# A change to a kernel

A Trainium2 kernel in raw Bass. Each change is traced through the code before it is run; then its result is given, and at the end why.

## The kernel

This version passes the check below. Parts that the changes do not touch are left out, as marked.

~~~python
import concourse.bass as bass
from concourse import mybir
from contextlib import ExitStack
FP32 = mybir.dt.float32
FP32R = mybir.dt.float32r
BF16 = mybir.dt.bfloat16
I32 = mybir.dt.int32
U32 = mybir.dt.uint32
ALU = mybir.AluOpType
ACT = mybir.ActivationFunctionType
AX = mybir.AxisListType
EPS = 1e-5
P = 128
def build(nc, x, adj, nodemask, weight, w_ih, w_hh, b_ih, b_hh, gate_w, gate_b, w1, b1, w2, b2, gamma, beta, out):
    B, N, D = x.shape
    L = weight.shape[0]
    E, _, F = w1.shape
    K = 2
    C = N // P
    FC = F // P
    T = B * N
    S = 2
    G = B // S
    ST = S * L
# ... lines 25 to 31 stand in the diff
    SKIP = 1 << 20
    RING = 4
    LOADS = 8
    dispatched = nc.dram_tensor("dispatched", [E * REGION + P, ROW], FP32, kind="Internal").ap()
    result = nc.dram_tensor("result", [K * T, D], FP32, kind="Internal").ap()
    ctx = ExitStack()
    with ctx:
        def sb(name, shape, dt=FP32):
            return ctx.enter_context(nc.sbuf_tensor(name, shape, dt))
        def sem(name):
            return ctx.enter_context(nc.semaphore(name))
        ident = sb("ident", [P, P])
        lower = sb("lower", [P, P], BF16)
        ones = sb("ones", [P, P], BF16)
# ... lines 46 to 48 left out
        pad = sb("pad", [P, ROW])
# ... lines 50 to 65 left out
        base_e = sb("base_e", [P, E])
        adj_raw = [sb(f"adj_raw{s}", [P, C, N]) for s in range(S)]
        edges_all = sb("edges_all", [P, S * C * N], FP32R)
        edges = [edges_all[:, s * C * N:(s + 1) * C * N].rearrange("p (c n) -> p c n", c=C) for s in range(S)]
        h = [sb(f"h{s}", [P, N]) for s in range(S)]
        halves = sb("halves", [P, S, 4, N], FP32R)
        h_hi, h_lo = ([halves[:, s, i, :] for s in range(S)] for i in (0, 1))
        ht_hi, ht_lo = ([halves[:, s, i, :].rearrange("p (c d) -> p c d", c=C) for s in range(S)] for i in (2, 3))
        agg_hi = sb("agg_hi", [P, N], FP32R)
        agg_lo = sb("agg_lo", [P, N], FP32R)
        r_sb = sb("r_sb", [P, N])
        z_sb = sb("z_sb", [P, N])
        n_sb = sb("n_sb", [P, N])
        t_sb = sb("t_sb", [P, N])
        d_sb = sb("d_sb", [P, N])
# ... lines 81 to 87 left out
        payload = [sb(f"payload{s}", [P, C, K, ROW]) for s in range(S)]
        xfT = sb("xfT", [P, N])
# ... lines 90 to 94 left out
        both = sb("both", [P, C * E], BF16)
# ... lines 96 to 100 left out
        region_e = sb("region_e", [P, E])
        tile_at = sb("tile_at", [P, 2])
        tile_late = sb("tile_late", [P, 2])
        taken = sb("taken", [P, E + 1])
        open_e = sb("open_e", [P, E])
        passed_e = sb("passed_e", [P, E])
        count_i = sb("count_i", [P, E], I32)
        count_f = sb("count_f", [P, E])
        tiles_e = sb("tiles_e", [P, E])
        tile_end = sb("tile_end", [P, E])
        no_more = sb("no_more", [P, E])
        ended = sb("ended", [P, 2, E])
        ended_tiles = sb("ended_tiles", [P, 2, E])
        tile_expert = sb("tile_expert", [P, 2])
        tile_first = sb("tile_first", [P, 2])
        tile_row = sb("tile_row", [P, 2])
        clipped = sb("clipped", [P, 2, 2])
        tile_map = xn[0][0:1, :, :].rearrange("o c d -> o (c d)").bitcast(I32)
        MAP_ROWS = 2 * P
        assert EARLY <= P < TILES <= 2 * P
        pad_rows = sb("pad_rows", [1, E], I32)
        bias_raw = sb("bias_raw", [E, F + D])
        bias_hi = sb("bias_hi", [E, F + D], FP32R)
        bias_lo = bias_raw
        two_rows = sb("two_rows", [P, P], FP32R)
        b1_parts = edges_all
# ... lines 127 to 141 stand in the diff
        weight_raw = [r_sb[:, l * D:(l + 1) * D] for l in range(4)] + [z_sb[:, 0:D]]
        weightT = [n_sb[:, l * D:(l + 1) * D] for l in range(4)] + [z_sb[:, D:2 * D]]
        w_ih_raw = t_sb[:, 0:3 * D].rearrange("p (g e) -> p g e", g=3)
        w_hh_raw = xfT[:, 0:3 * D].rearrange("p (g e) -> p g e", g=3)
        w_ihT = d_sb[:, 0:3 * D]
        raw = [payload[0][:, :, :, :].rearrange("p c k r -> p (c k r)")[:, 0:1024],
               payload[1][:, :, :, :].rearrange("p c k r -> p (c k r)")[:, 0:1024]]
        bank = [ctx.enter_context(nc.psum_tensor(f"bank{i}", [P, 512], FP32)) for i in range(8)]
        ps_agg, ps_r, ps_z, ps_in, ps_hn, ps_t, ps_prep, ps_post = bank
        w2_flat = w2_parts[:, :, :, :].rearrange("p c i d -> p (c i d)")
        fused_bank = [ps_t, ps_in, ps_post, ps_r, ps_z]
        post_bank = [ps_post, ps_prep]
        ps_y = bank[0:RING]
        ps_up, ps_hid, ps_down, ps_xs = bank[0:2], bank[2:4], bank[4:6], bank[6:8]
# ... lines 156 to 190 left out
        mapping, mapped, map_done, map_ready = sem("mapping"), sem("mapped"), sem("map_done"), sem("map_ready")
        padded = sem("padded")
        pool_held = sem("pool_held")
        slot_loaded = [sem(f"slot_loaded{u}") for u in range(SLOTS)]
        xs_t_done, xs_hi_ready, xs_lo_ready, up_done, hid_ready = (sem(n) for n in ("xs_t_done", "xs_hi_ready", "xs_lo_ready", "up_done", "hid_ready"))
        hid_t_done, hid_hi_ready, hid_lo_ready, down_done, res_part, res_ready = (sem(n) for n in ("hid_t_done", "hid_hi_ready", "hid_lo_ready", "down_done", "res_part", "res_ready"))
        res_sent = [sem(f"res_sent{u}") for u in range(SLOTS)]
# ... lines 198 to 209 left out
            (3, "a"): ["logits 0"], (3, "b"): ["chosen 0"],
            (4, "a"): ["places 0"], (4, "b"): ["slots 0"],
            (5, "a"): ["logits 1"], (5, "b"): ["chosen 1"],
            (6, "a"): ["places 1"], (6, "b"): ["slots 1"],
            (7, "a"): ["prep_stats 1"], (7, "b"): ["edges 0"],
            (8, "a"): ["edges 1", "prep_moments 1"], (8, "b"): ["edges 2"],
            (9, "a"): ["x1"], (9, "b"): ["edges 3"]}
        POST_RSTD, PREP_RSTD = {1: 0, 2: 1}, {2: 0, 8: 1}
        POST_NORM, PREP_NORM = {1: 0, 2: 1}, {3: 0, 9: 1}
        POST_T, POST_GATE, POST_COUNT = {2: 0, 3: 1}, {3: 0, 4: 1}, {4: 0, 6: 1}
        POST_COPY, POST_WEIGHT = {2: 0, 3: 1}, {4: 0, 6: 1}
        SEND = {4: (0, 0), 5: (0, 1), 6: (1, 0), 7: (1, 1)}
        assert S == 2 and ST == 10
# ... lines 223 to 228 stand in the diff
                return w1.rearrange("e h f -> h e f")[:, half * 4:half * 4 + 4, :]
            return w2.rearrange("e (c p) d -> p (e c) d", p=P)[:, half * 8:half * 8 + 8, :]
        def before(g, k, first, last):
            if k == 0 and first:
                return None
            return g * ST + (k - 1), (k - 1) % S, (g if k else g - 1), (k - 1) % ST >= ST - S, not (last and k > 0)
        def expert_parts(i):
            half = i % (LOADS // 2)
            if i < LOADS // 2:
                return w1_hi[:, half * 1024:(half + 1) * 1024], w1_lo[:, half * 1024:(half + 1) * 1024]
            return tuple(w2_parts[:, half * 8:half * 8 + 8, part, :] for part in range(2))
        def raw_piece(i):
            return raw[i % 2] if i < LOADS // 2 else raw[i % 2].rearrange("p (a d) -> p a d", d=D)
        def groups(eng, step):
            for k in range(ST):
                step(0, k, True, False)
            with eng.Fori(1, G - 1) as g:
                for k in range(ST):
# ... lines 247 to 265 stand in the diff
                skip_runtime_bounds_check_because="sums of counts from 0 on that the shapes bound, or clipped to these bounds on the chip")
            return loaded
        def tile_values(eng, at, n, most):
            return map_values(eng, tile_map[0:1, bass.ds(at, n)], most)
        def batches(eng, unit):
            first, turns = RING + 1, (B - 3 - (RING + 1)) // RING
            for b in range(-3, first):
                unit(b, b)
            with eng.Fori(0, turns) as i:
                for q in range(RING):
                    unit(i * RING + (first + q), first + q)
            for b in range(first + turns * RING, B + 2):
                unit(b, b)
        @block.sync
        def _(sp):
            x_rows = x.rearrange("b (c p) d -> p (b c) d", p=P)
            sp.dma_start(x1[:, 0:S * C, :], x_rows[:, 0:S * C, :]).then_inc(loaded_x0, 16)
            sp.dma_start(r_sb[:, :].rearrange("p (l e) -> p l e", l=4), weight[0:4, :, :].rearrange("l d e -> d l e")).then_inc(loaded_weights, 16)
# ... lines 284 to 296 left out
            sp.dma_start(dispatched[E * REGION:E * REGION + P, :], pad[:, :]).then_inc(padded, 16)
            for dst, src in ((gate_b_sb, gate_b), (gamma_sb, gamma), (beta_sb, beta)):
                sp.dma_start(dst[:, :], src.rearrange("(a n) -> a n", a=1).to_broadcast([P, src.shape[0]])).then_inc(loaded_consts, 16)
# ... lines 300 to 308 left out
            for part, row in ((bias_hi[:, :].bitcast(FP32), 0), (bias_lo[:, :], 32)):
                for parts, at, width in ((b1_parts, 0, F), (b2_parts, F, D)):
                    sp.dma_start(parts[row:row + 1, :].bitcast(FP32).rearrange("o (e f) -> o e f", e=E), part[:, at:at + width]).then_inc(bias_placed, 16)
            def load_slots(i, reused):
                for u in range(SLOTS):
                    if reused:
                        sp.wait_ge(res_sent[u], i * 2 * 16)
                    for j, row in enumerate(tile_values(sp, i * (2 * SLOTS) + (2 * u + MAP_ROWS), 2, E * REGION)):
                        sp.dma_start(slot[u][:, j, :], dispatched[bass.ds(row, P), :]).then_inc(slot_loaded[u], 16)
            sp.wait_ge(map_ready, 1)
# ... lines 319 to 321 left out
            sp.wait_ge(map_ready, 2)
            for e in range(0, E, 2):
                for row in map_values(sp, pad_rows[0:1, e:e + 2], E * REGION - P):
                    sp.dma_start(dispatched[bass.ds(row, P), :], pad[:, :]).then_inc(padded, 16)
            with sp.Fori(1, EARLY // (2 * SLOTS)) as i:
                load_slots(i, True)
            sp.wait_ge(map_ready, 3)
# ... lines 329 to 331 left out
            with sp.Fori(EARLY // (2 * SLOTS), PAIRS // SLOTS) as i:
# ... lines 333 to 351 left out
        def _(pool):
            pool.memset(ident[:, :], 0.0).then_inc(consts_set, 1)
# ... lines 354 to 357 left out
            pool.affine_select(out=ident[:, :], in_=ident[:, :], compare_op=ALU.not_equal, fill=1.0, base=0,
# ... lines 359 to 363 left out
            pool.iota(base_e[:, :], [[REGION, E]], base=0, channel_multiplier=0, allow_small_or_imprecise_dtypes=True).then_inc(consts_set, 1)
            pool.iota(dest[:, :, :], [[P, B * C], [T, K]], base=0, channel_multiplier=1).then_inc(consts_set, 1)
            pool.iota(region_e[:, :], [[REGION, E]], base=0, channel_multiplier=0, allow_small_or_imprecise_dtypes=True).then_inc(consts_set, 1)
            pool.iota(tile_at[:, :], [[P, 2]], base=0, channel_multiplier=1, allow_small_or_imprecise_dtypes=True).then_inc(consts_set, 1)
            pool.iota(tile_late[:, :], [[P, 2]], base=-EARLY, channel_multiplier=1, allow_small_or_imprecise_dtypes=True).then_inc(consts_set, 1)
            pool.memset(no_more[:, :], 0.0).then_inc(consts_set, 1)
# ... lines 370 to 376 left out
            def rstd_of(i, summed, norm, powered, ready):
# ... lines 378 to 380 left out
                pool.tensor_tensor(norm[:, :, 0], norm[:, :, 0], norm[:, :, 1], ALU.mult).then_inc(ready, 1)
            def low_part(s, i):
                pool.wait_ge(h_hi_ready, i + 1)
                pool.tensor_tensor(h_lo[s], h[s][:, :], h_hi[s].bitcast(FP32), ALU.subtract).then_inc(h_lo_ready, 1)
# ... lines 385 to 388 left out
            def send_rows(g, s, half):
# ... lines 390 to 393 left out
                for c in range(half * C // 2, (half + 1) * C // 2):
                    for k in range(K):
                        pool.indirect_dma_start(
                            out=dispatched[:, :],
                            out_offset=bass.IndirectOffsetOnAxis(ap=slots[s][:, c * K + k:c * K + k + 1], axis=0),
                            in_=payload[s][:, c, k, :], in_offset=None).then_inc(row_sent[s], 16)
            def split_lo(i):
                hi, lo = expert_parts(i)
                pool.wait_ge(expert_hi_ready, i + 1)
                pool.tensor_tensor(lo, raw_piece(i), hi.bitcast(FP32), ALU.subtract).then_inc(experts_split, 1)
            def step(g, k, first, last):
# ... lines 405 to 416 left out
                if first and k == LOADS:
# ... lines 418 to 420 left out
                    pool.tensor_tensor(bias_raw[:, :], bias_raw[:, :], bias_hi[:, :].bitcast(FP32), ALU.subtract).then_inc(bias_split, 1)
# ... lines 422 to 427 left out
                low_part(s, s)
            groups(pool, step)
            pool.wait_ge(z_done, G * ST)
            pool.wait_ge(bias_split, 1)
            pool.memset(b1_parts[:, :].bitcast(FP32), 0.0).then_inc(bias_zeroed, 1)
            sent(G - 1)
            for s in range(S):
                rstd2_of(G - 1, s)
            pool.memset(b2_parts.bitcast(FP32), 0.0).then_inc(bias_zeroed, 1)
            for s in range(S):
                for half in range(2):
                    send_rows(G - 1, s, half)
            def hold(n, static):
# ... lines 441 to 447 stand in the diff
                pool.wait_ge(res_ready, p + 1)
                hold(p, static)
                for j in range(2):
                    pool.indirect_dma_start(
                        out=result[:, :], out_offset=bass.IndirectOffsetOnAxis(ap=slot[u][:, j, D + 1:D + 2].bitcast(U32), axis=0),
                        in_=res[u][:, j, :], in_offset=None, bounds_check=K * T - 1, oob_is_err=False).then_inc(res_sent[u], 16)
            pairs(pool, send_results)
            for u in range(SLOTS):
                pool.wait_ge(res_sent[u], PAIRS // SLOTS * 2 * 16)
            pool.sem_inc(results_in, 1)
            def norms(b, static):
                if 0 <= static < B:
                    rstd_of(b, norm3_ready, norm3[static % RING], power3_ready, rstd3_ready)
                if 0 <= static + 1 < B:
                    q = (static + 1) % RING
                    pool.tensor_tensor(x_beta[q], x1[:, bass.ds((b + 1) * C, C), :], beta_sb[:, None, :].to_broadcast([P, C, D]), ALU.add).then_inc(x_beta_ready, 1)
            batches(pool, norms)
        @block.tensor
        def _(pe):
# ... lines 467 to 474 left out
            pe.transpose(ps_agg[:, 0:nrow], rows[:, :], ident[0:nrow, 0:nrow]).then_inc(w_transposed, 1)
            pe.wait_ge(loaded_weights, 64)
            for i in range(3):
                pe.transpose(ps_in[:, i * D:(i + 1) * D], w_ih_raw[:, i, :], ident[:, :])
                last = pe.transpose(ps_hn[:, i * D:(i + 1) * D], w_hh_raw[:, i, :], ident[:, :])
            for l in range(L):
                last = pe.transpose((ps_r if l < 4 else ps_z)[:, (l % 4) * D:(l % 4 + 1) * D], weight_raw[l], ident[:, :])
# ... lines 482 to 500 left out
            def transpose_h(previous, half):
                st, s = previous[:2]
                pe.wait_ge(h_ready, st * 2 + half + 1)
                for c in range(half * C // 2, (half + 1) * C // 2):
                    last = pe.transpose(ps_t[:, c * P:(c + 1) * P], h[s][:, c * P:(c + 1) * P], ident[:, :])
                if half:
                    last.then_inc(t_done, 1)
            def transpose_prepared(g, s):
                pe.wait_ge(xn_ready, post_index(g, s) + 1)
                for c in range(C):
                    last = pe.transpose(ps_prep[:, c * P:(c + 1) * P], xn[s][:, c, :], ident[:, :])
                last.then_inc(prep_t_done, 1)
            def transpose_post(g, s):
                i = post_index(g, s)
                pe.wait_ge(payload_ready, i + 1)
                for c in range(C):
                    last = pe.transpose(post_bank[s][:, c * P:(c + 1) * P], payload[s][:, c, 0, 0:D], ident[:, :])
                last.then_inc(post_t_done, 1)
            def gate(g, s):
                i = post_index(g, s)
                pe.wait_ge(xfT_ready, i + 1)
                for c in range(C):
                    last = pe.matmul(post_bank[s][:, c * E:(c + 1) * E], lhsT=xfT[:, c * P:(c + 1) * P], rhs=gate_w_sb[:, :], start=True, stop=True)
# ... lines 524 to 533 left out
            def step(g, k, first, last):
# ... lines 535 to 541 left out
                if previous:
# ... lines 543 to 545 left out
                    elif k == 0:
# ... lines 547 to 562 left out
                if not (last and k == ST - 1):
                    if k == ST - 1:
                        pe.wait_ge(edges_ready[0], g + 2)
                    elif k + 1 < S:
# ... lines 567 to 585 left out
            for s in range(S):
                transpose_post(G - 1, s)
                if s:
                    count(G - 1, s - 1)
                gate(G - 1, s)
                if s == 0:
                    pe.wait_ge(mapped, 1)
                    for i in range(2):
                        last = pe.matmul(ps_agg[0:1, i * EARLY:(i + 1) * EARLY], lhsT=clipped[:, i, 0:1], rhs=ident[:, 0:EARLY], start=True, stop=True)
                    last.then_inc(map_done, 1)
            count(G - 1, S - 1)
            pe.wait_ge(map_ready, 2)
            pe.wait_ge(bias_placed, 4 * 16)
            pe.wait_ge(experts_split, LOADS)
            near = {}
            def load_experts(p, static):
                low, high = max(static - 2, 0), min(static + 2, PAIRS)
# ... lines 603 to 614 stand in the diff
                        pe.wait_ge(hid_ready, p - 1)
                    for j in range(2):
                        o = ps_up[q][:, j * F:(j + 1) * F]
                        hi, lo = (xs[q][:, j * P:(j + 1) * P] for xs in (xs_hi, xs_lo))
                        pe.matmul(o, lhsT=two_rows[:, :], rhs=b1_parts[:, bass.ds(e_up[j] * F, F)], start=True, stop=False)
                        pe.matmul(o, lhsT=lo, rhs=w1_hi[:, bass.ds(e_up[j] * F, F)], start=False, stop=False)
                        pe.matmul(o, lhsT=hi, rhs=w1_lo[:, bass.ds(e_up[j] * F, F)], start=False, stop=False)
                        last = pe.matmul(o, lhsT=hi, rhs=w1_hi[:, bass.ds(e_up[j] * F, F)], start=False, stop=True)
                    last.then_inc(up_done, 1)
                if hidden:
                    r = 1 - q
                    pe.wait_ge(hid_ready, p)
                    if static >= 3:
                        pe.wait_ge(hid_lo_ready, p - 2)
                    for j in range(2):
                        for c in range(FC):
                            last = pe.transpose(ps_hid[r][:, (j * FC + c) * P:(j * FC + c + 1) * P], hid[r][:, j, c * P:(c + 1) * P], ident[:, :])
# ... lines 632 to 638 stand in the diff
                        last = pe.transpose(ps_xs[q][:, j * P:(j + 1) * P], slot[u][:, j, 0:D], ident[:, :])
                    last.then_inc(xs_t_done, 1)
                if down:
                    pe.wait_ge(hid_lo_ready, p - 1)
                    if static >= 4:
                        pe.wait_ge(res_ready, p - 3)
                    for j in range(2):
                        o = ps_down[q][:, j * 2 * D:(j + 1) * 2 * D]
                        pe.matmul(o[:, 0:D], lhsT=two_rows[:, :], rhs=b2_parts[:, bass.ds(e_down[j] * D, D)], start=True, stop=False, skip_group_check=True)
                        for c in range(FC):
                            hi, lo = (x[q][:, (j * FC + c) * P:(j * FC + c + 1) * P] for x in (hid_hi, hid_lo))
                            at = e_down[j] * (FC * 2 * D) + c * 2 * D
# ... lines 651 to 665 stand in the diff
                    pe.wait_ge(loaded_y[q], (b - q) * (32 // RING) + 32)
                    if static >= RING:
                        pe.wait_ge(yn_ready, b + 1 - RING)
                    pe.matmul(ps_y[q][:, :], lhsT=ident[:, :], rhs=y0[q], start=True, stop=False)
                    pe.matmul(ps_y[q][:, :], lhsT=ident[:, :], rhs=y1[q], start=False, stop=False)
                    pe.wait_ge(xf_ready, b + 1)
                    pe.matmul(ps_y[q][:, :], lhsT=ident[:, :], rhs=xf[q], start=False, stop=True).then_inc(y_ready, 1)
            batches(pe, add_up)
        @block.scalar
        def _(act):
            def copy(o, i):
                return act.activation(o, i, ACT.Copy)
            act.dma_start(rows[0:3, :], b_ih.rearrange("(g f) -> g f", f=D)).then_inc(loaded_rows, 16)
            act.dma_start(rows[3:6, :], b_hh.rearrange("(g f) -> g f", f=D)).then_inc(loaded_rows, 16)
# ... lines 680 to 697 left out
            def post_norm(g, s):
                i = post_index(g, s)
                act.wait_ge(rstd2_ready, i + 1)
                normalised(lambda c: payload[s][:, c, :, 0:D],
                           lambda c: x1[:, bass.ds(i * C + c, 1), :].to_broadcast([P, K, D]), norm2[s]).then_inc(payload_ready, 1)
            def post_copy(g, s):
                i = post_index(g, s)
                act.wait_ge(post_t_done, i + 1)
                copy(xfT[:, :], post_bank[s][:, :]).then_inc(xfT_ready, 1)
            def gate_weights(g, s):
                i = post_index(g, s)
                act.wait_ge(both_ready, i + 1)
                act.activation(payload[s][:, :, :, D], margin[s][:, :, :], ACT.Sigmoid).then_inc(gate_weight_ready, 1)
            def step(g, k, first, last):
# ... lines 712 to 715 left out
                act.activation(r_sb[:, :], ps_r[:, :], ACT.Sigmoid, bias=bias_rz[:, 0:1]).then_inc(r_ready, 1)
                previous = before(g, k, first, last)
                if previous:
# ... lines 719 to 723 left out
                    elif followed:
# ... lines 725 to 727 left out
                act.activation(z_sb[:, :], ps_z[:, :], ACT.Sigmoid, bias=bias_rz[:, 1:2]).then_inc(z_ready, 1)
                act.wait_ge(pre_n_ready, st + 1)
                for i in range(2):
                    half = slice(i * N // 2, (i + 1) * N // 2)
                    act.activation(n_sb[:, half], t_sb[:, half], ACT.Tanh, bias=cols[:, 2:3]).then_inc(n_ready, 1)
# ... lines 733 to 748 left out
            copy(w_hh_hi[:, :], ps_hn[:, 0:3 * D]).then_inc(w_hi_ready, 1)
            prep_norm(0, 1)
            prepared(0, 0, 0)
            for l in range(L):
                act.wait_ge(w_fused, l + 1)
                copy(w_fused_hi[:, l, :], fused_bank[l][:, 0:3 * D]).then_inc(w_hi_ready, 1)
                if l == 1:
                    prepared(0, 1, 1)
            act.wait_ge(bias_ready, 1)
            split_agg(0)
            groups(act, step)
            for s in range(S):
                post_norm(G - 1, s)
# ... lines 762 to 768 stand in the diff
                    if static >= 2:
                        act.wait_ge(hid_t_done, p - 1)
                    act.activation(hid[q], ps_up[q][:, :].rearrange("p (j f) -> p j f", j=2), ACT.Relu).then_inc(hid_ready, 1)
                if 0 <= static - 1 < PAIRS:
                    r = 1 - q
                    act.wait_ge(hid_t_done, p)
                    if static >= 3:
                        act.wait_ge(down_done, p - 2)
                    copy(hid_hi[r], ps_hid[r][:, :]).then_inc(hid_hi_ready, 1)
                if 0 <= static + 2 < PAIRS:
                    act.wait_ge(xs_t_done, p + 3)
                    copy(xs_hi[q], ps_xs[q][:, 0:2 * P]).then_inc(xs_hi_ready, 1)
            pairs(act, unit)
            def norms(b, static):
                if 0 <= static + 1 < B:
# ... lines 784 to 786 left out
                    for c in range(C):
                        i = (b + 1) * C + c
                        last = act.activation(xf[q][:, c * D:(c + 1) * D], x1[:, bass.ds(i, 1), :], ACT.Identity,
# ... lines 790 to 799 left out
        def _(dve):
# ... lines 801 to 806 left out
            def moments(stat, norm, stat_ready, aggr_ready, ready, i):
# ... lines 808 to 813 left out
                v.tensor_scalar(norm[:, :, 0], norm[:, :, 0], -1.0, None, ALU.mult)
                v.tensor_scalar(norm[:, :, 1], norm[:, :, 1], EPS, None, ALU.add).then_inc(ready, 1)
# ... lines 816 to 826 left out
            def prepared(g, s, i):
                v.wait_ge(ht_hi_ready, i + 1)
                v.tensor_tensor(ht_lo[s], xn[s][:, :, :], ht_hi[s].bitcast(FP32), ALU.subtract).then_inc(ht_lo_ready, 1)
            def split_agg(st):
                v.wait_ge(agg_hi_ready, st + 1)
                v.tensor_tensor(agg_lo[:, :], ps_agg[:, :], agg_hi[:, :].bitcast(FP32), ALU.subtract).then_inc(agg_lo_ready, 1)
            def post_x1(g, s):
                i = post_index(g, s)
                v.wait_ge(t_done, g * ST + ST - S + s + 1)
                for c in range(C):
                    b = i * C + c
                    last = v.scalar_tensor_tensor(x1[:, bass.ds(b, 1), :], ps_t[:, c * P:(c + 1) * P], cols[:, bass.ds(6 + b, 1)],
                                                  x1[:, bass.ds(b, 1), :], ALU.mult, ALU.add)
                last.then_inc(x1_ready, 1)
            def post_dest(g, s):
                i = post_index(g, s)
                v.wait_ge(payload_ready, i + 1)
                v.tensor_copy(payload[s][:, :, :, D + 1].bitcast(I32), dest[:, bass.ds(i * C, C), :])
                v.tensor_copy(norm2_all[:, bass.ds(i * C, C), :], norm2[s][:, :, :])
            def post_gate(g, s, part):
                i = post_index(g, s)
                done = [ROUTE_STARTS[part]]
                def chain(ins, then_max=False):
                    done[0] += 1
                    ins.then_inc(route, 1)
                    v.wait_ge(route, i * ROUTE_STEPS + done[0])
                    if then_max:
                        v.memset(held[:, :], 0.0)
                if part == 0:
                    v.wait_ge(logits_done, i + 1)
                    chain(v.tensor_tensor(logits[:, :, :], post_bank[s][:, 0:C * E].rearrange("p (c e) -> p c e", c=C),
                                          gate_b_sb[:, None, :].to_broadcast([P, C, E]), ALU.add), True)
                    for c in range(C):
                        last = v.max(top[:, c, :], logits[:, c, :])
                    chain(last, True)
                elif part == 1:
                    v.tensor_tensor(margin[s][:, :, 0], top[:, :, 0], top[:, :, 1], ALU.subtract)
                    v.tensor_tensor(margin[s][:, :, 1], top[:, :, 1], top[:, :, 0], ALU.subtract)
                    for c in range(C):
                        last = v.max_index(top_at[:, c, :], top[:, c, :], logits[:, c, :])
                    chain(last)
                    chain(v.tensor_copy(chosen[:, :, :], top_at[:, :, 0:K]))
                    chain(v.tensor_tensor(onehot[:, :, :, :], iota_e[:, None, None, :].to_broadcast([P, C, K, E]),
                                          chosen[:, :, :, None].to_broadcast([P, C, K, E]), ALU.is_equal))
                    v.tensor_tensor(both[:, :].rearrange("p (c e) -> p c e", c=C), onehot[:, :, 0, :], onehot[:, :, 1, :], ALU.add).then_inc(both_ready, 1)
                elif part == 2:
                    v.wait_ge(prefix_done, i + 1)
                    chain(v.tensor_tensor(place[:, :, :], post_bank[s][:, 0:C * E].rearrange("p (c e) -> p c e", c=C),
                                          base_e[:, None, :].to_broadcast([P, C, E]), ALU.add))
                    chain(v.tensor_tensor(base_e[:, :], post_bank[s][:, C * E:(C + 1) * E], base_e[:, :], ALU.add))
                    for k in range(K):
                        last = v.tensor_tensor(picked[:, :, k, :], onehot[:, :, k, :], place[:, :, :], ALU.mult)
                    chain(last, True)
                else:
                    chain(v.tensor_reduce(slots_f[:, :, :], picked[:, :, :, :], AX.X, ALU.add))
                    v.tensor_copy(slots[s][:, :].rearrange("p (c k) -> p c k", c=C), slots_f[:, :, :]).then_inc(slots_ready, 1)
                assert done[0] == (*ROUTE_STARTS[1:], ROUTE_STEPS)[part]
            def extras(g, k, at, first, last):
                for work in VECTOR_WORK.get((k, at), []):
# ... lines 886 to 890 left out
                    elif name == "edges":
# ... lines 892 to 899 left out
                    elif name.startswith("prep"):
                        if not last:
                            (prep_stats if name == "prep_stats" else prep_moments)(g + 1, n)
                    elif not first:
# ... lines 904 to 909 left out
                if last and k == ST - 1 and at == "b":
# ... lines 911 to 913 left out
            def step(g, k, first, last):
                st = g * ST + k
                s = k % S
                halves_of = [slice(i * N // 2, (i + 1) * N // 2) for i in range(2)]
                v.wait_ge(r_ready, st + 1)
                v.scalar_tensor_tensor(t_sb[:, :], ps_hn[:, :], cols[:, 5:6], r_sb[:, :], ALU.add, ALU.mult).then_inc(rh_done, 1)
# ... lines 920 to 924 left out
                if previous:
                    pst, ps, pg, last_layer, followed = previous
                    if not last_layer:
                        v.wait_ge(ht_hi_ready, pst + 3)
                        v.tensor_tensor(ht_lo[ps], ps_t[:, :].rearrange("p (c d) -> p c d", c=C), ht_hi[ps].bitcast(FP32), ALU.subtract).then_inc(ht_lo_ready, 1)
                    elif followed:
# ... lines 931 to 933 left out
                v.tensor_tensor(t_sb[:, :], ps_in[:, :], t_sb[:, :], ALU.add).then_inc(pre_n_ready, 1)
                extras(g, k, "a", first, last)
                for i, half in enumerate(halves_of):
                    v.wait_ge(n_ready, st * 2 + i + 1)
                    v.tensor_tensor(d_sb[:, half], h[s][:, half], n_sb[:, half], ALU.subtract).then_inc(d_ready, 1)
                if not (last and k == ST - 1):
                    split_agg(st + 1)
                for i, half in enumerate(halves_of):
                    v.wait_ge(d_ready, st * 2 + i + 1)
                    v.tensor_tensor(d_sb[:, half], d_sb[:, half], z_sb[:, half], ALU.mult).then_inc(zd_ready, 1)
                for i, half in enumerate(halves_of):
                    v.wait_ge(zd_ready, st * 2 + i + 1)
                    v.tensor_tensor(h[s][:, half], n_sb[:, half], d_sb[:, half], ALU.add).then_inc(h_ready, 1)
# ... lines 947 to 955 left out
            v.tensor_copy(n_sb[:, :], ps_r[:, :]).then_inc(w_copied, 1)
            v.tensor_copy(weightT[4], ps_z[:, 0:D]).then_inc(w_copied, 1)
            v.wait_ge(bias_ready, 1)
            v.tensor_tensor(bias_rz[:, :], cols[:, 0:2], cols[:, 3:5], ALU.add).then_inc(w_copied, 1)
            v.wait_ge(w_hi_ready, 1)
            v.tensor_tensor(w_hh_lo[:, :], ps_hn[:, 0:3 * D], w_hh_hi[:, :].bitcast(FP32), ALU.subtract).then_inc(w_lo_ready, 1)
            v.wait_ge(loaded_adj[0], 16)
            make_edges(0, 0, slice(0, C)).then_inc(edges_ready[0], 1)
            prepared(0, 0, 0)
            for l in range(L):
                v.wait_ge(w_hi_ready, l + 2)
                v.tensor_tensor(w_fused_lo[:, l, :], fused_bank[l][:, 0:3 * D], w_fused_hi[:, l, :].bitcast(FP32), ALU.subtract).then_inc(w_lo_ready, 1)
                if l == 1:
                    prepared(0, 1, 1)
                if l == 2:
                    v.wait_ge(loaded_adj[1], 16)
                    make_edges(0, 1, slice(0, C)).then_inc(edges_ready[1], 1)
            split_agg(0)
            groups(v, step)
# ... lines 975 to 1017 stand in the diff
                if s == 0:
                    v.wait_ge(map_done, 1)
                    v.tensor_copy(tile_map[:, 0:EARLY], ps_agg[0:1, 0:EARLY])
                    v.tensor_copy(tile_map[:, MAP_ROWS:MAP_ROWS + EARLY], ps_agg[0:1, EARLY:2 * EARLY]).then_inc(map_ready, 1)
                for part in range(1, len(PARTS)):
# ... lines 1023 to 1030 stand in the diff
                    v.tensor_tensor(hid_lo[r], ps_hid[r][:, :], hid_hi[r].bitcast(FP32), ALU.subtract).then_inc(hid_lo_ready, 1)
                if 0 <= static + 2 < PAIRS:
                    v.wait_ge(xs_hi_ready, p + 3)
                    v.tensor_tensor(xs_lo[q], ps_xs[q][:, 0:2 * P], xs_hi[q].bitcast(FP32), ALU.subtract).then_inc(xs_lo_ready, 1)
                if 0 <= static - 2 < PAIRS:
                    u = (static - 2) % SLOTS
                    v.wait_ge(down_done, p - 1)
                    down = ps_down[q][:, :].rearrange("p (j i d) -> p j i d", j=2, i=2)
                    for j in range(2):
                        v.tensor_scalar(res[u][:, j, :], down[:, j, 0, :], slot[u][:, j, D:D + 1], None, ALU.mult).then_inc(res_part, 1)
                    for j in range(2):
# ... lines 1042 to 1048 stand in the diff
                if before:
                    v.wait_ge(yn_ready, b - 1)
                    v.tensor_tensor(final[r], final[r], gamma_sb[:, None, :].to_broadcast([P, C, D]), ALU.mult).then_inc(scaled_ready, 1)
                if now:
                    v.wait_ge(y_ready, b + 1)
                    v.memset(held[:, :], 0.0)
                    for c in range(C):
                        last = v.bn_stats(stat2[:, c, :], ps_y[q][:, c * D:(c + 1) * D])
                    last.then_inc(y_stats, 1)
                    v.wait_ge(y_stats, b + 1)
                    v.memset(held[:, :], 0.0)
                    for c in range(C):
                        last = v.bn_aggr(norm3[q][:, c, :], stat2[:, c, :])
                    last.then_inc(y_aggr, 1)
                if before:
                    v.wait_ge(scaled_ready, b - 1)
                    v.wait_ge(x_beta_ready, b - 1)
                    v.tensor_tensor(final[r], final[r], x_beta[r], ALU.add).then_inc(final_ready, 1)
                if now:
                    v.wait_ge(y_aggr, b + 1)
                    v.tensor_scalar(norm3[q][:, :, 0], norm3[q][:, :, 0], -1.0, None, ALU.mult)
                    v.tensor_scalar(norm3[q][:, :, 1], norm3[q][:, :, 1], EPS, None, ALU.add).then_inc(norm3_ready, 1)
# ... lines 1071 to 1088 left out
~~~

## The check

Each version is built for the chip and then run in the instruction-level simulator with its race detector on. The run must end, and the outputs must be finite and agree with the reference within bounds. A version can fail by a data race, a semaphore race, a deadlock, NaN or inf, wrong values, a read of memory that it has not written, or a refusal by the build. The simulator fills memory that was never written with NaN and refuses most reads of bytes that still belong to an earlier tile. The race detector takes semaphore waits and drains, with what follows from them, as order. Queue order serves between TensorE's matmuls and transposes, except in the row-tile case below; on another engine it does not order a compute instruction's write after an earlier compute instruction's read, whatever the distance. It also counts as data races, when nothing orders them, two engines on one PSUM bank and 32-partition quadrant, reads included; two matmuls from different row tiles of one tiling mode into one bank and quadrant; and two Pool instructions in which different Q7 cores both read or both write the same 16 partitions, the cores being counted from each operand's start partition. A wait on an engine's compute instruction covers its earlier compute instructions. Most reads of SBUF or PSUM bytes last written under another tensor's name are refused, padding included.

## Change 1, to the kernel above

~~~diff
--- before.py
+++ after.py
@@ -25,7 +25,7 @@
     ROW = D + 2
     REGION = T + P
     TILES = (K * T + E * (P - 1)) // P
-    SLOTS = 8
+    SLOTS = 12
     TILES += -TILES % (2 * SLOTS)
     PAIRS = TILES // 2
     EARLY = (K * (B - S) * N - E * (P - 1)) // P // (2 * SLOTS) * (2 * SLOTS)
@@ -127,15 +127,16 @@
         b2_parts = halves[:, 0, :, :].rearrange("p i n -> p (i n)")
         assert E * F == S * C * N and E * D == 4 * N
         room = [adj_raw[q][:, 1:4, :].rearrange("p c n -> p (c n)") for q in range(2)]
-        out_room = [r_sb, z_sb, n_sb, t_sb]
-        slot = [room[u % 2][:, u // 2 * 2 * ROW:(u // 2 + 1) * 2 * ROW].rearrange("p (j r) -> p j r", j=2) for u in range(SLOTS)]
+        out_room = [r_sb, z_sb, n_sb, t_sb, xfT, d_sb]
+        slot = [room[u % 2][:, u // 2 * 2 * ROW:(u // 2 + 1) * 2 * ROW].rearrange("p (j r) -> p j r", j=2) for u in range(SLOTS - 2)]
+        slot += [h[q][:, 0:2 * ROW].rearrange("p (j r) -> p j r", j=2) for q in range(2)]
         res = [out_room[u // 2][:, u % 2 * 2 * D:(u % 2 + 1) * 2 * D].rearrange("p (j d) -> p j d", j=2) for u in range(SLOTS)]
         hid = [adj_raw[q][:, 0, :].rearrange("p (j f) -> p j f", j=2) for q in range(2)]
         xs_hi, xs_lo = ([halves[:, 1, i, q * 2 * P:(q + 1) * 2 * P] for q in range(2)] for i in (0, 1))
         hid_hi = [halves[:, 1, 2, :], agg_hi[:, :]]
         hid_lo = [halves[:, 1, 3, :], agg_lo[:, :]]
         y0, y1 = ([edges_all[:, (k * 4 + q) * N:(k * 4 + q + 1) * N].bitcast(FP32) for q in range(RING)] for k in range(K))
-        xf = [h[0][:, :], h[1][:, :], xfT[:, :], d_sb[:, :]]
+        xf = [payload[q][:, :, :, :].rearrange("p c k r -> p (c k r)")[:, i * N:(i + 1) * N] for q in range(2) for i in range(2)]
         x_beta = [adj_raw[0][:, q, :].rearrange("p (c d) -> p c d", c=C) for q in range(RING)]
         final = [adj_raw[1][:, q, :].rearrange("p (c d) -> p c d", c=C) for q in range(RING)]
         norm3 = [sb(f"norm3{q}", [P, C, 2]) for q in range(RING)]
@@ -223,6 +224,7 @@
         CONSTS = 16
         ROUTE_STARTS = (0, 2, 5, 8)
         ROUTE_STEPS = 9
+        LATE_MAP = 8
         def w_piece(i):
             half = i % (LOADS // 2)
             if i < LOADS // 2:
@@ -247,19 +249,14 @@
                     step(g, k, False, False)
             for k in range(ST):
                 step(G - 1, k, False, True)
-        def pairs(eng, unit, late_map=None):
+        def pairs(eng, unit):
             for p in range(-2, SLOTS):
-                unit(p, p)
-            if late_map:
-                late_map()
+                unit(p, p, 0)
             with eng.Fori(1, PAIRS // SLOTS - 1) as i:
                 for u in range(SLOTS):
-                    unit(i * SLOTS + u, SLOTS + u)
+                    unit(i * SLOTS + u, SLOTS + u, i)
             for p in range(PAIRS - SLOTS, PAIRS + 2):
-                unit(p, p)
-        def loads_until(p, static):
-            u = static % SLOTS
-            return (p - u) * (2 * 16 // SLOTS) + 2 * 16
+                unit(p, p, PAIRS // SLOTS - 1)
         def map_values(eng, values, most):
             _, loaded = nc.values_load_multi_w_load_instructions(
                 values, engines=[eng.engine], min_val=0, max_val=most, bass_reorder=False,
@@ -441,7 +438,7 @@
                 if static:
                     pool.wait_ge(pool_held, n)
                 pool.tensor_tensor(held_pool[:, :], exponent[:, 0:1], exponent[:, 0:1], ALU.add).then_inc(pool_held, 1)
-            def send_results(p, static):
+            def send_results(p, static, turn):
                 if not 0 <= static < PAIRS:
                     return
                 u = static % SLOTS
@@ -603,12 +600,19 @@
                 values = tile_values(pe, p * 2 + 2 * (low - static), 2 * (high - low), E - 1)
                 near.clear()
                 near.update({low + n: values[2 * n:2 * n + 2] for n in range(high - low)})
-            def unit(p, static):
+            def unit(p, static, turn):
                 q = static % 2
                 up, hidden, down, rows_in = (0 <= static + ahead < PAIRS for ahead in (0, -1, -2, 2))
                 if static >= 0 and static % 2 == 0:
                     load_experts(p, static)
                 e_up, e_down = near.get(static), near.get(static - 2)
+                if static == LATE_MAP + 1:
+                    pe.wait_ge(mapped, 2)
+                    for i in range(2):
+                        at = 2 * P + i * (TILES - EARLY)
+                        pe.matmul(bank[7][0:1, at:at + P - EARLY], lhsT=clipped[:, i, 0:1], rhs=ident[:, EARLY:P], start=True, stop=True)
+                        last = pe.matmul(bank[7][0:1, at + P - EARLY:at + TILES - EARLY], lhsT=clipped[:, i, 1:2], rhs=ident[:, 0:TILES - P], start=True, stop=True)
+                    last.then_inc(map_done, 1)
                 if up:
                     pe.wait_ge(xs_lo_ready, p + 1)
                     if static >= 2:
@@ -632,7 +636,11 @@
                     last.then_inc(hid_t_done, 1)
                 if rows_in:
                     u = (static + 2) % SLOTS
-                    pe.wait_ge(slot_loaded[u], loads_until(p + 2, static + 2))
+                    if static == LATE_MAP + 1:
+                        pe.wait_ge(map_ready, 3)
+                    if static >= 0:
+                        turn += (static % SLOTS + 2) // SLOTS
+                    pe.wait_ge(slot_loaded[u], turn * (2 * 16) + 2 * 16)
                     if static >= 0:
                         pe.wait_ge(xs_lo_ready, p + 1)
                     for j in range(2):
@@ -651,15 +659,7 @@
                             last = pe.matmul(o, lhsT=hi, rhs=w2_flat[:, bass.ds(at, 2 * D)], start=False, stop=(c == FC - 1), skip_group_check=True)
                             last = pe.matmul(o[:, 0:D], lhsT=lo, rhs=w2_flat[:, bass.ds(at, D)], start=False, stop=(c == FC - 1), skip_group_check=True)
                     last.then_inc(down_done, 1)
-            def late_map():
-                pe.wait_ge(mapped, 2)
-                for i in range(2):
-                    at = 2 * P + i * (TILES - EARLY)
-                    pe.matmul(bank[7][0:1, at:at + P - EARLY], lhsT=clipped[:, i, 0:1], rhs=ident[:, EARLY:P], start=True, stop=True)
-                    last = pe.matmul(bank[7][0:1, at + P - EARLY:at + TILES - EARLY], lhsT=clipped[:, i, 1:2], rhs=ident[:, 0:TILES - P], start=True, stop=True)
-                last.then_inc(map_done, 1)
-                pe.wait_ge(map_ready, 3)
-            pairs(pe, unit, late_map)
+            pairs(pe, unit)
             def add_up(b, static):
                 if 0 <= static < B:
                     q = static % RING
@@ -762,7 +762,7 @@
                 post_copy(G - 1, s)
             for s in range(S):
                 gate_weights(G - 1, s)
-            def unit(p, static):
+            def unit(p, static, turn):
                 q = static % 2
                 if 0 <= static < PAIRS:
                     act.wait_ge(up_done, p + 1)
@@ -975,43 +975,44 @@
             post_x1(G - 1, S - 1)
             post_stats(G - 1, S - 1)
             post_moments(G - 1, S - 1)
+            MAP_PARTS = 4
             steps = [0]
             def chain(ins):
                 steps[0] += 1
                 ins.then_inc(mapping, 1)
                 v.wait_ge(mapping, steps[0])
-            def map_tiles(late):
+            def map_tiles(late, part):
                 at = tile_late if late else tile_at
-                chain(v.tensor_tensor(count_f[:, :], base_e[:, :], region_e[:, :], ALU.subtract))
-                chain(v.tensor_scalar(count_i[:, :], count_f[:, :], float(P - 1 if late else 0), None, ALU.add))
-                chain(v.tensor_scalar(count_i[:, :], count_i[:, :], 7, None, ALU.arith_shift_right))
-                chain(v.tensor_copy(tiles_e[:, :], count_i[:, :]))
-                v.tensor_tensor(passed_e[:, :], tiles_e[:, :], taken[:, 1:E + 1], ALU.subtract)
-                chain(v.tensor_tensor(open_e[:, :], tiles_e[:, :], taken[:, 0:E], ALU.subtract))
-                chain(v.tensor_tensor_scan(tile_end[:, :], open_e[:, :], no_more[:, :], 0.0, ALU.add, ALU.add))
-                chain(v.tensor_tensor(ended[:, :, :], tile_end[:, None, :].to_broadcast([P, 2, E]), at[:, :, None].to_broadcast([P, 2, E]), ALU.is_le))
-                v.tensor_reduce(tile_expert[:, :], ended[:, :, :], AX.X, ALU.add)
-                chain(v.tensor_tensor(ended_tiles[:, :, :], ended[:, :, :], passed_e[:, None, :].to_broadcast([P, 2, E]), ALU.mult))
-                chain(v.tensor_reduce(tile_first[:, :], ended_tiles[:, :, :], AX.X, ALU.add))
-                chain(v.tensor_tensor(tile_first[:, :], at[:, :], tile_first[:, :], ALU.subtract))
-                chain(v.tensor_tensor(tile_first[:, :], tile_first[:, :], taken[:, 0:1].to_broadcast([P, 2]), ALU.add))
-                chain(v.tensor_scalar(tile_first[:, :], tile_first[:, :], float(P), None, ALU.mult))
-                chain(v.scalar_tensor_tensor(tile_row[:, :], tile_expert[:, :], float(REGION), tile_first[:, :], ALU.mult, ALU.add))
-                v.tensor_scalar(clipped[:, 1, :], tile_row[:, :], float(E * REGION), None, ALU.min)
-                v.tensor_scalar(clipped[:, 0, :], tile_expert[:, :], float(E - 1), None, ALU.min).then_inc(mapped, 1)
-                if not late:
-                    chain(v.tensor_tensor(count_f[:, :], tiles_e[:, :], tile_end[:, :], ALU.subtract))
-                    chain(v.tensor_scalar(count_f[:, :], count_f[:, :], float(EARLY), None, ALU.add))
-                    chain(v.tensor_scalar(count_f[:, :], count_f[:, :], 0.0, None, ALU.max))
-                    chain(v.tensor_tensor(taken[:, 0:E], count_f[:, :], tiles_e[:, :], ALU.min))
-            def late_map():
-                map_tiles(True)
-                v.wait_ge(map_done, 2)
-                new = TILES - EARLY
-                v.tensor_copy(tile_map[:, EARLY:TILES], bank[7][0:1, 2 * P:2 * P + new])
-                v.tensor_copy(tile_map[:, MAP_ROWS + EARLY:MAP_ROWS + TILES], bank[7][0:1, 2 * P + new:2 * P + 2 * new]).then_inc(map_ready, 1)
+                if part == 0:
+                    chain(v.tensor_tensor(count_f[:, :], base_e[:, :], region_e[:, :], ALU.subtract))
+                    chain(v.tensor_scalar(count_i[:, :], count_f[:, :], float(P - 1 if late else 0), None, ALU.add))
+                    chain(v.tensor_scalar(count_i[:, :], count_i[:, :], 7, None, ALU.arith_shift_right))
+                    chain(v.tensor_copy(tiles_e[:, :], count_i[:, :]))
+                elif part == 1:
+                    v.tensor_tensor(passed_e[:, :], tiles_e[:, :], taken[:, 1:E + 1], ALU.subtract)
+                    chain(v.tensor_tensor(open_e[:, :], tiles_e[:, :], taken[:, 0:E], ALU.subtract))
+                    chain(v.tensor_tensor_scan(tile_end[:, :], open_e[:, :], no_more[:, :], 0.0, ALU.add, ALU.add))
+                    chain(v.tensor_tensor(ended[:, :, :], tile_end[:, None, :].to_broadcast([P, 2, E]), at[:, :, None].to_broadcast([P, 2, E]), ALU.is_le))
+                elif part == 2:
+                    v.tensor_reduce(tile_expert[:, :], ended[:, :, :], AX.X, ALU.add)
+                    chain(v.tensor_tensor(ended_tiles[:, :, :], ended[:, :, :], passed_e[:, None, :].to_broadcast([P, 2, E]), ALU.mult))
+                    chain(v.tensor_reduce(tile_first[:, :], ended_tiles[:, :, :], AX.X, ALU.add))
+                    chain(v.tensor_tensor(tile_first[:, :], at[:, :], tile_first[:, :], ALU.subtract))
+                    chain(v.tensor_tensor(tile_first[:, :], tile_first[:, :], taken[:, 0:1].to_broadcast([P, 2]), ALU.add))
+                else:
+                    chain(v.tensor_scalar(tile_first[:, :], tile_first[:, :], float(P), None, ALU.mult))
+                    chain(v.scalar_tensor_tensor(tile_row[:, :], tile_expert[:, :], float(REGION), tile_first[:, :], ALU.mult, ALU.add))
+                    v.tensor_scalar(clipped[:, 1, :], tile_row[:, :], float(E * REGION), None, ALU.min)
+                    v.tensor_scalar(clipped[:, 0, :], tile_expert[:, :], float(E - 1), None, ALU.min).then_inc(mapped, 1)
+            def take_early():
+                chain(v.tensor_tensor(count_f[:, :], tiles_e[:, :], tile_end[:, :], ALU.subtract))
+                chain(v.tensor_scalar(count_f[:, :], count_f[:, :], float(EARLY), None, ALU.add))
+                chain(v.tensor_scalar(count_f[:, :], count_f[:, :], 0.0, None, ALU.max))
+                chain(v.tensor_tensor(taken[:, 0:E], count_f[:, :], tiles_e[:, :], ALU.min))
             chain(v.memset(taken[:, :], 0.0))
-            map_tiles(False)
+            for part in range(MAP_PARTS):
+                map_tiles(False, part)
+            take_early()
             for s in range(S):
                 post_dest(G - 1, s)
                 post_gate(G - 1, s, 0)
@@ -1023,8 +1024,15 @@
                     post_gate(G - 1, s, part)
             v.wait_ge(slots_ready, B)
             v.tensor_copy(pad_rows[:, :], base_e[0:1, :]).then_inc(map_ready, 1)
-            def unit(p, static):
+            def unit(p, static, turn):
                 q = static % 2
+                if 0 <= LATE_MAP - static <= MAP_PARTS and static != LATE_MAP:
+                    map_tiles(True, MAP_PARTS - (LATE_MAP - static))
+                if static == LATE_MAP + 1:
+                    v.wait_ge(map_done, 2)
+                    new = TILES - EARLY
+                    v.tensor_copy(tile_map[:, EARLY:TILES], bank[7][0:1, 2 * P:2 * P + new])
+                    v.tensor_copy(tile_map[:, MAP_ROWS + EARLY:MAP_ROWS + TILES], bank[7][0:1, 2 * P + new:2 * P + 2 * new]).then_inc(map_ready, 1)
                 if 0 <= static - 1 < PAIRS:
                     r = 1 - q
                     v.wait_ge(hid_hi_ready, p)
@@ -1042,7 +1050,7 @@
                         v.wait_ge(res_part, (p - 2) * 2 + j + 1)
                         last = v.scalar_tensor_tensor(res[u][:, j, :], down[:, j, 1, :], slot[u][:, j, D:D + 1], res[u][:, j, :], ALU.mult, ALU.add)
                     last.then_inc(res_ready, 1)
-            pairs(v, unit, late_map)
+            pairs(v, unit)
             def finish(b, static):
                 now, before = 0 <= static < B, 0 <= static - 2 < B
                 q, r = static % RING, (static - 2) % RING
~~~

### Trace

1. Hunks in diff order.
- `SLOTS` goes from 8 to 12. This touches `TILES`, `PAIRS`, `EARLY`, `slot_loaded` and `res_sent`.
- `out_room` gains `xfT` and `d_sb`. Slots 10 and 11 lie in `h[0]` and `h[1]`. `xf` moves into `payload`.
- `LATE_MAP = 8` is new.
- `pairs` passes `turn`; the `late_map` hook and `loads_until` are removed.
- `send_results` takes `turn`.
- PE `unit`: the late-map matmuls into `bank[7]` run at static 9, waiting on `mapped` 2 and incrementing `map_done`.
- PE `rows_in`: `map_ready` 3 wait at static 9; the `slot_loaded` count comes from `turn`.
- PE `late_map` is removed.
- ACT `unit` takes `turn`.
- DVE `map_tiles` is split into four parts; `take_early` is separated.
- DVE `unit`: map parts at statics 4 to 7; copy out of `bank[7]` at static 9.
- DVE `pairs` loses the hook.

2. Shapes. Banks of 512 and `bank[:, c*P]` for C chunks suggest N=512, C=4, D=128. `E*D == 4*N` gives E=16, and `E*F == S*C*N` = 4096 gives F=256. ROW=130. B is not printed. `EARLY <= 128 < TILES <= 256` bounds it. For B=16: T=8192, TILES=(16384+2032)//128=143, rounded to 144 for both 16 and 24. EARLY=(14336−2032)//128=96, which is a multiple of 16 and of 24. PAIRS=72, and 72//12=6. B=20 would give TILES 175→192 and EARLY 120, also inside the assert; B=16 is used below. The assert holds: 96 ≤ 128 < 144.

3. Room. Slots 0 to 9 use `u//2` up to 4, ending at column 5·260=1300 of the 3·512=1536 in `room`. Slots 10 and 11 take 260 of 512 columns of `h`. `res[11]` is `d_sb[:, 256:512]`. `xf` takes columns 0 to 1024 of C·K·ROW=1040. All views stay in bounds and under their own tensor names. No SBUF is added. Eight semaphores are added; the total cannot be formed from the printed lines.

4. Static matching. In the loop `static` runs 12 to 23, and in the tail 60 to 73. Thus `static == 9` and statics 4 to 7 occur only in the unrolled head, once each. The part index is 4−(8−static), giving 0,1,2,3 at statics 4,5,6,7. The Python counter `steps[0]` therefore advances outside any `Fori`, in program order.

5. `slot_loaded` counts. Each turn of `load_slots` adds 32 per slot. Static −2: u=0, turn 0, wait 32. Static 9: (9+2)//12=0, u=11, wait 32. Static 10: turn 1, u=0, wait 64, pair 12. Loop i=1, u=0: static 12, turn 1+0, slot 2, pair 14, wait 64. Loop i=4, u=11: pair 61, turn 5, wait 192. Tail static 69: turn 5+(9+2)//12=5, slot 11, pair 71, wait 192. All equal (pair//12+1)·32. `turn +=` on the loop value rebinds a local expression.

6. Is there a cycle around the late map? DVE part 3 at static 7 increments `mapped` to 2. Before it DVE unit 6 needs `hid_hi_ready` 6, `xs_hi_ready` 9 and `down_done` 5, all produced by PE units up to 6. PE waits on `mapped` 2 at unit 9. DVE unit 9 waits on `map_done` 2 at its top, and PE issues those matmuls at the top of its unit 9, after unit 8, which needs only DVE units up to 7. PE then waits on `xs_lo_ready` 10 (DVE unit 7), `hid_ready` 9, `hid_lo_ready` 7 and `map_ready` 3, which DVE gives right after `map_done`. SP waits on `map_ready` 3 after turns 1 to 3, and of the `map_ready` counts turn 0 needs only 1. No cycle forms.

7. `bank[7]` is `ps_xs[1]`, used at odd statics. The late matmuls write partition 0, columns 256 to 352 (at=256 and 304, widths 32+16), so quadrant 0. The Trainium skill, PSUM — Partial Sum Buffer, states that two engines in one bank and quadrant collide even on disjoint columns. Each other user of `bank[7]` is checked in turn.

8. PE's late write against earlier readers. At static 7 ACT runs `copy(xs_hi[q], ps_xs[q][:, 0:2 * P])`, raising `xs_hi_ready` to 10. DVE then runs `v.tensor_tensor(xs_lo[q], ps_xs[q][:, 0:2 * P], ...)`, raising `xs_lo_ready` to 10. Both read `bank[7]` over all quadrants. In DVE unit 7 the map part comes first: `mapped` reaches 2 before that `xs_lo` read. So `pe.wait_ge(mapped, 2)` covers neither read.

9. Do PE's earlier waits cover them? Unit 8 waits on:
- `xs_lo_ready` 9, which is DVE unit 6, on bank 6.
- `hid_lo_ready` 6, and 7 in `down`. `hid_lo_ready` reaches p in DVE unit p, so 7 is unit 7's `hid_lo` instruction. It stands before the `xs_lo` instruction of the same unit and before the `xs_hi_ready` 10 wait.
- `res_ready` p−3=5, from DVE unit 6 (pair 4).
- `hid_ready` 8, from ACT's first instruction of unit 7, ahead of its `xs_hi` copy.
- `slot_loaded[10]`, turn 0, which comes from SP after `map_ready` 1.

None reaches `xs_lo_ready` 10. In unit 9 the wait `pe.wait_ge(xs_lo_ready, p + 1)` = 10 is placed under `if up:`, after the late matmuls. The PE write to `bank[7]` quadrant 0 is therefore unordered with both ACT's and DVE's reads from unit 7.

10. How did the passing version close this? Its `late_map` ran after unit 7 and waited on `mapped` 2, which DVE raised after its whole unit 7. That covered DVE's `xs_lo` read and, through `xs_hi_ready`, ACT's copy. Moving the map to the top of unit 7 removes that cover. DVE's `xs_lo` read carries no increment that PE awaits before the matmuls.

11. DVE's copy out of `bank[7]` against PE's unit-9 transposes: `pe.wait_ge(map_ready, 3)` precedes them in `rows_in`. ACT's next read follows `xs_t_done`. This side is ordered.

12. `tile_map` late columns 96 to 144. `load_experts` at statics up to 10 reads columns below 24. Later columns are read after PE's `map_ready` 3 wait. The written ranges are disjoint from the early reads.

13. New aliases.
- Slots 10 and 11 overwrite `h` after `map_ready` 1. That follows DVE's `post_x1(G-1, S-1)`, which waited on `t_done`, and DVE's own `h` updates. Pool's `low_part` reads for the final steps depend on left-out lines 405 to 416.
- `res[8]` and `res[9]` in `xfT`: PE's `gate` read is covered by DVE's `logits_done` wait.
- `res[10]` and `res[11]` in `d_sb`: DVE's last reads incremented `h_ready`, awaited through `t_done`.
- `xf` in `payload` against `send_rows`: the deciding waits are partly left out.

14. Chains across split parts. Each part ends in `chain`, except part 3 of the early map, whose `clipped` writes precede `take_early` as before. The late part 0 reads `base_e` after its chained update. Late `clipped` writes follow the `map_done` 1 wait.

15. Weighing. The counts, bounds and deadlock checks close. Steps 8 to 10 leave a definite missing edge on printed lines: PE's late-map matmuls into `bank[7]` quadrant 0 against ACT's and DVE's reads of `ps_xs[1]` from unit 7. It is met early in the expert phase and does not depend on schedule, because no wait orders the accesses. The forecast is a PSUM bank data race.

Verdict before the run: it fails with a data race (chance of passing: 6 in 100).

### Result

The version failed with a data race.

~~~text
PsumBankConflict: PSUM bank conflict (core 0): PE WRITE(bank7) and the earlier Activation READ(bank7) both use PSUM bank 7, partitions 0-31, and nothing orders them: the earlier instruction is Activation instruction #778 and engine PE is only synchronized with Activation instructions through #777.
Prior Instruction I-8006 : ACT Activation wait:S[xs_t_done]>=10 out=[dt.float32r@halves_set+2304:[[4096, 128], [1, 256]]] in=[dt.float32@bank7_set:[[512, 128], [1, 256]], 0, 1, 0] func=ActivationFunctionType.Copy  update:S[xs_hi_ready]++1
Current Instruction I-4288 :  PE Matmult wait:S[mapped]>=2 out=[dt.float32@bank7_set+256:[[512, 1], [1, 32]]] in=[dt.float32@ident_set+96:[[128, 128], [1, 32]], dt.float32@clipped_set:[[4, 128], [1, 1]]] start_tensor_calc=True stop_tensor_calc=True tile_size=(128, 32) tile_position=(0, 0) 
~~~

## Trying a fix

Step 9 found this: Activation I-8006, the copy waiting for `xs_t_done` 10, reads bank 7 in unit 7; PE I-4288 waits only for `mapped` 2. PE synchronization stops at Activation #777, one short of #778. The late matmuls need `xs_lo_ready` 10 first, covering both readers.

~~~diff
--- before.py
+++ after.py
@@ -609,4 +609,5 @@
                 if static == LATE_MAP + 1:
                     pe.wait_ge(mapped, 2)
+                    pe.wait_ge(xs_lo_ready, p + 1)
                     for i in range(2):
                         at = 2 * P + i * (TILES - EARLY)
~~~

At static 9 the added wait asks for 10, which DVE raises in unit 7 after awaiting `xs_hi_ready` 10. It therefore orders the Activation copy and the DVE subtraction before the PE write. DVE reaches that increment before its unit 9 waits for `map_done`, and PE already supplied `xs_t_done` 10 in unit 7, so no cycle forms. What remains is the `payload` and `h` aliases, whose deciding waits are partly left out and could hide a second race. Chance of passing: 85 in 100.

The patched version passed the check.

The run bears out the missing order and shows no further fault behind it in the checker; the patched version was not run on a chip. The patch cures the fault: the wait for 10 comes before the late matmuls and follows both reads. It gives up only a start of those matmuls ahead of DVE's unit 7 read, and keeps the whole change. The pass clears the `payload` and `h` aliases for the checker only.

## Why change 1 failed

The deciding rule is the check's own: two engines on one PSUM bank and 32-partition quadrant need an order, reads included. In the original kernel DVE raised `mapped` to 2 after its whole unit 7, and that covered both reads.

The Trainium skill, PSUM — Partial Sum Buffer, states that such accesses, when they overlap in time, raise a collision error even on disjoint columns and mostly give the colliding readers wrong data, so a chip is exposed too (not run).

The trace in hindsight. Steps 8 and 9 decided it and named the reported pair. Step 14 is false in "except part 3 of the early map": part 3 ends on `.then_inc(mapped, 1)` without `chain` in both maps. Step 6 is false in "all produced by PE units up to 6": ACT raises `hid_hi_ready` and `xs_hi_ready` after PE's transposes, and of the three only `down_done` comes from PE; its finding of no cycle stands. Step 2 guessed B=16; `ident_set+96` and width 32 confirm EARLY=96, not B, so TILES=144 and PAIRS=72 in the later steps stay likely. Steps 6 and 9 rested on left-out SP lines for turn 0, and step 13 on left-out waits. The second unordered reader, DVE's `xs_lo` read, is not in the message, and the patched version orders it with the same wait.

To carry over. When a semaphore increment moves earlier in an engine's stream, list the accesses it used to cover transitively and check that each one that conflicts with what the waiter does next is still ordered, by this wait or another. For a matmul into a shared PSUM bank the conflicting accesses of other engines are every ACT and DVE read or write of that bank and quadrant, whatever the columns.
